# A change to a kernel

A Trainium2 kernel in raw Bass. Each change is traced through the code before it is run; then its result is given, and at the end why.

## The inputs

From the reference program:

~~~python
kernel_name = 'mk_decoder_postln_d2_seqx_r8_2d2056'
~~~

The reference program's inputs, by name, type and shape:

~~~text
x: float32 [2, 512, 128]
ctx_768: float32 [2, 77, 96]
mask_BxS_bf1: bool [2, 512]
mask_BxS2_bf1: bool [2, 77]
L0_attn_w_attn: float32 [128, 384]
L0_attn_w_proj: float32 [128, 128]
L0_xattn_Wq: float32 [128, 128]
L0_xattn_Wk: float32 [96, 128]
L0_xattn_Wv: float32 [96, 128]
L0_xattn_W_film_in: float32 [128, 256]
L0_xattn_b_film_in: float32 [256]
L0_xattn_W_film_out: float32 [128, 256]
L0_xattn_b_film_out: float32 [256]
L0_xattn_g_norm_in: float32 [128]
L0_xattn_b_norm_in: float32 [128]
L0_xattn_g_norm_out: float32 [128]
L0_xattn_b_norm_out: float32 [128]
L0_xattn_g_ffn: float32 [128]
L0_xattn_b_ffn: float32 [128]
L0_xattn_W1: float32 [128, 512]
L0_xattn_b1: float32 [512]
L0_xattn_W2: float32 [512, 128]
L0_xattn_b2: float32 [128]
L0_xattn_log_dt: float32 [128]
L0_xattn_A_re: float32 [128, 64]
L0_xattn_A_im: float32 [128, 64]
L0_xattn_C_re: float32 [128, 64]
L0_xattn_C_im: float32 [128, 64]
L0_xattn_D_skip: float32 [128]
L0_xattn_mod_gate: float32 []
L0_ffn_sim_matrix: float32 [128, 16]
L0_ffn_gates: float32 [16]
L0_ffn_q_proj: float32 [16, 128, 64]
L0_ffn_k_proj: float32 [16, 128, 64]
L0_ffn_v_proj: float32 [16, 128, 64]
L0_ffn_o_proj: float32 [16, 64, 128]
L1_attn_Wq: float32 [64, 128]
L1_attn_Wk: float32 [64, 128]
L1_attn_Wv: float32 [64, 128]
L1_attn_Qc: float32 [8, 64, 64]
L1_attn_Vc: float32 [8, 64, 128]
L1_attn_Wa_w: float32 [512, 128]
L1_attn_Wa_b: float32 [512]
L1_attn_Wo: float32 [128, 1024]
L1_attn_gamma: float32 [128]
L1_attn_beta: float32 [128]
L1_xattn_Wq: float32 [128, 128]
L1_xattn_bq: float32 [128]
L1_xattn_Wk: float32 [96, 128]
L1_xattn_bk: float32 [128]
L1_xattn_Wv: float32 [96, 128]
L1_xattn_bv: float32 [128]
L1_xattn_Wo: float32 [128, 128]
L1_xattn_bo: float32 [128]
L1_ffn_Wg: float32 [128, 16]
L1_ffn_W1: float32 [16, 128, 256]
L1_ffn_b1: float32 [16, 256]
L1_ffn_W11: float32 [16, 128, 256]
L1_ffn_b11: float32 [16, 256]
L1_ffn_W2: float32 [16, 256, 128]
L1_ffn_b2: float32 [16, 128]
L1_ffn_Ws1: float32 [128, 512]
L1_ffn_bs1: float32 [512]
L1_ffn_Ws11: float32 [128, 512]
L1_ffn_bs11: float32 [512]
L1_ffn_Ws2: float32 [512, 128]
L1_ffn_bs2: float32 [128]
~~~

## The kernel

This version passes the check below. Parts that the changes do not touch are left out, as marked.

~~~python
from contextlib import ExitStack
import numpy as np
import concourse.bass as bass
from concourse import mybir
F32 = mybir.dt.float32
BF16 = mybir.dt.bfloat16
U8 = mybir.dt.uint8
U32 = mybir.dt.uint32
ALU = mybir.AluOpType
ACT = mybir.ActivationFunctionType
AX = mybir.AxisListType
P = 128
B, T, C = 2, 512, 128
NT = B * T // P
HT = NT // B
BANKS = 8
F32R = mybir.dt.float32r
VERY_LOW = -3.0e38
def spread(ap, axis, shape):
    return ap.unsqueeze(axis).broadcast_to(shape)
# ... lines 21 to 24 left out
        ins = pe.matmul(out, weights[w], data[d], start=(start and n == 0),
                        stop=(stop and n == 2), **kw)
# ... lines 27 to 33 left out
        self.eng, self.sem, self.n = eng, sem, start
    def mark(self, ins):
        ins.then_inc(self.sem, 1)
        self.n += 1
    def wait(self):
        self.eng.wait_ge(self.sem, self.n)
# ... lines 40 to 44 left out
        self.ps, self.filled, self.drained, self.use = ps, filled, drained, use
# ... lines 46 to 48 left out
    def ready(self, eng):
        eng.wait_ge(self.filled, self.use)
    def taken(self, eng):
        eng.wait_ge(self.drained, self.use)
class Ring:
    def __init__(self, core):
        self.core, self.uses = core, [0] * BANKS
# ... lines 56 to 68 left out
        self.filled = [self.sem(f"bank{k}_filled") for k in range(BANKS)]
        self.drained = [self.sem(f"bank{k}_drained") for k in range(BANKS)]
        self.ring = Ring(self)
# ... lines 72 to 78 left out
    def sem(self, name):
        return self.ctx.enter_context(self.nc.semaphore(name))
# ... lines 81 to 95 left out
        for group, dst, src in self.to_load:
# ... lines 97 to 104 left out
        self.core, self.at, self.end = core, at, end
# ... lines 106 to 112 left out
        self.core.tiles[name] = self(name, shape, dt)
# ... lines 114 to 116 left out
        self.core = core
# ... lines 118 to 127 left out
        self.core = core
# ... lines 129 to 137 left out
    def dve(self, dve, step, src, dst, eps=1e-5, ready=None):
        k = self.on_dve % 2
        self.on_dve += 1
        var, root, square = self.var[:, k], self.root[:, k], self.square[:, k]
        for i in range(HT):
            step.mark(dve.bn_stats(self.stats[:, k, i], src[:, i]))
        step.wait()
        for i in range(HT):
            step.mark(dve.bn_aggr(self.mean_var[:, k, i], self.stats[:, k, i]))
        step.wait()
        dve.tensor_scalar(var, self.mean_var[:, k, :, 1], eps, None, ALU.add).then_inc(self.variance_ready, 1)
        dve.wait_ge(self.root_ready, self.on_dve)
        step(dve.tensor_tensor(square, root, root, ALU.mult))
        step(dve.scalar_tensor_tensor(square, square, -0.5, var, ALU.mult, ALU.mult))
        step(dve.scalar_tensor_tensor(root, square, 1.5, root, ALU.add, ALU.mult))
        for i in range(HT):
            ins = dve.tensor_scalar(dst[:, i], src[:, i], self.mean_var[:, k, i, 0:1], root[:, i:i + 1],
                                    ALU.subtract, ALU.mult)
            if ready is None:
                step.mark(ins)
            else:
                ins.then_inc(ready, 1)
# ... lines 160 to 162 left out
    def act(self, act, step):
        k = self.on_act % 2
        self.on_act += 1
        act.wait_ge(self.variance_ready, self.on_act)
        step(act.activation(self.log[:, k], self.var[:, k], ACT.Ln))
        act.activation(self.root[:, k], self.log[:, k], ACT.Exp, scale=-0.5).then_inc(self.root_ready, 1)
# ... lines 169 to 173 left out
def load_all(core, x):
# ... lines 175 to 192 left out
    core.ident16, core.bias16 = (core.tile(n, [P, P], BF16) for n in ("ident16", "bias16"))
    core.size = core.tile("x_size", [P, NT + NE])
    core.gates = core.nc.dram_tensor("ea_gates", [NE, B, T], F32, kind="Internal").ap()
    core.rounded, core.w_split = core.sem("ea_operands_rounded"), core.sem("ea_weights_split")
    named = [p for p in plan if p[0] != "x"]
    for group, name, shape, dt, _ in named:
        if name in KEPT:
            core.resident(name, shape or list(io[name].shape), dt)
    core.experts_at = core.room("experts_room", EXPERTS_ROOM, core.experts)
    core.first_at = core.room("first_room", FIRST_ROOM, core.early)
    core.first = Region(core, core.first_at, core.first_at + FIRST_ROOM)
    for group, name, shape, dt, _ in named:
# ... lines 205 to 210 left out
    core.to_load_first = [p for p in plan if p[0] == "ssk"]
    core.to_load = [p for p in plan if p[0] != "ssk"]
def load_waves(core, waves, experts):
    io = core.io
    core.waves_to_load = send(core, [("kernel_dft", whole(waves.resident(n, [P, LT, T])), io[n].rearrange("(l p) f -> p l f", p=P))
                for n in ("cos_lag", "sin_lag")])
    experts.resident("w_qkv", list(io["w_qkv"].shape))
    experts.resident("w_o", [P, NE // 2, P])
    core.experts_to_load = send(core, [("ea", whole(core.tiles["w_qkv"]), io["w_qkv"]),
                ("ea", whole(core.tiles["w_o"]), io["w_o"].rearrange("(j e) d c -> (e d) j c", e=2))])
def whole(tile):
    return tile[tuple(slice(None) for _ in tile.shape)]
def late(core, plan, group, name, shape=None, dt=F32, src=None):
# ... lines 224 to 240 left out
    plan.append(("em", whole(core.tiles["em_causal"]), io["causal"]))
    core.slots = core.nc.dram_tensor("em_slots", [SLOTS * P, ROW], F32, kind="Internal").ap()
    core.results = core.nc.dram_tensor("em_results", [(2 * NT + SLOTS) * P, P], F32, kind="Internal").ap()
    core.pool_dma = [core.sem(f"em_pool_dma{n}_landed") for n in range(NT)]
# ... lines 245 to 250 left out
            plan.append(("em", core.tiles[name][:, units], io[name][:, units]))
# ... lines 252 to 254 left out
    for group, _, _ in plan:
        counts[group] = counts.get(group, 0) + 16
    for group, n in counts.items():
        core.loaded[group] = (core.sem(f"{group}_loaded"), n)
    return plan
def linear_attention(core, sb, kernel, x, out):
    H, D = 16, C // 16
    STRIPS, SH = 4, 4
    SW = P // STRIPS
    DIAG = SW + D
    def sem(name):
        return core.sem("lin_" + name)
# ... lines 267 to 270 left out
    qT = sb("lin_qT", [P, NT, P])
# ... lines 272 to 275 left out
    ones = sb("lin_ones", [P, P])
# ... lines 277 to 279 left out
    exp_of = sb("lin_exp_of", [P, 2, 512])
    relu_of = sb("lin_relu_of", [P, 2, 512])
    q_strip = sb("lin_q_strip", [P, 2, SH, P])
    scores = sb("lin_scores", [P, 2, STRIPS, SH, P])
# ... lines 284 to 286 left out
    features = []
# ... lines 288 to 300 left out
    for stage, g in order():
        plan += [f"{n[:2]}{g}{n[2:]}" if stage == "features" else f"{n}{g}" for n in stage_banks[stage]]
    ring = core.ring.plan(plan, range(STRIPS, BANKS - 1))
    running = core.bank[BANKS - 1][:, 0:2 * P]
    scored = core.banks[:, 0:STRIPS, :].rearrange("p r (j t) -> p r j t", j=SH)
    pads_ready = sem("pads_ready")
    elu_exp = sem("elu_exp")
    k_rows_relu = sem("k_rows_relu")
    elu_done = sem("elu_done")
    v_ready = sem("v_ready")
    heads_ready = sem("heads_ready")
    strip_ready = sem("strip_ready")
    scores_ready, scores_masked = sem("scores_ready"), sem("scores_masked")
# ... lines 314 to 318 left out
    def half(b):
        return slice(HT * b, HT * b + HT)
# ... lines 321 to 324 left out
    def tensor(pe):
        core.wait_loaded(pe, "x", "lin")
        def project_features(b):
# ... lines 328 to 337 left out
            for half in range(2):
                s = ring[f"ks{b}{half}"]
                s.claim(pe)
                for i in range(2):
                    ins = pe.matmul(s.ps[:, 2 * i * P:2 * (i + 1) * P], xT[:, 2 * half + i], w_attn[:, P:3 * P],
                                    start=True, stop=True)
                ins.then_inc(s.filled, 1)
        def score(g):
            pe.wait_ge(elu_done, 4 * (g // HT) + 2)
            pe.wait_ge(strip_ready, g + 1)
            if g:
                pe.wait_ge(scores_masked, g)
            for r in range(STRIPS):
                pe.matmul(core.bank[r][:, :], kT[strip(r), g], q_strip[strip(r), g % 2], start=True,
                          stop=True).then_inc(scores_ready, 1)
        def gather(g):
# ... lines 354 to 356 left out
            if g == 0:
                pe.wait_ge(pads_ready, 5)
            pe.wait_ge(v_ready, g // 2 + 1)
            ring[f"ks{g // HT}{g % HT // 2}"].taken(pe)
            pe.wait_ge(elu_done, 4 * (g // HT) + 4)
            if not last:
                if g == HT:
                    pe.wait_ge(state_ready, HT - 1)
                pe.matmul(running[:, 0:P], k_rows[:, g], v_diagonal(g), start=first, stop=False,
                          skip_group_check=True)
                pe.matmul(running[:, P:2 * P], k_rows[:, g], ones[:, :], start=False, stop=True,
# ... lines 368 to 390 left out
    def scalar(act):
        def features_of(b):
            s = ring[f"xT{b}"]
            s.ready(act)
            act.copy(xT[:, :], s.ps[:, :]).then_inc(s.drained, 1)
            if b == 0:
                load_exp_and_log(act)
            for n in range(4 * b, 4 * b + 4):
                name, _, _ = features[n]
                s = ring[name]
                s.ready(act)
                if n >= 2:
                    act.wait_ge(elu_done, n - 1)
                src = s.ps[:, :]
                if name[1] == "s":
                    src = s.ps[:, :].rearrange("p (i n) -> p i n", i=2)[:, :, 0:P]
                w = 512 if name[1] != "s" else 2 * P
                act.activation(exp_of[:, n % 2, 0:w], src, ACT.Exp).then_inc(elu_exp, 1)
                ins = act.activation(relu_of[:, n % 2, 0:w], src, ACT.Relu)
                if name[1] != "s":
                    ins.then_inc(s.drained, 1)
                else:
                    ins.then_inc(k_rows_relu, 1)
                    act.wait_ge(pads_ready, 2)
                    g = HT * b + 2 * (int(name[3]))
                    for i in range(2):
                        ins = act.copy(v_diagonal(g + i),
                                       s.ps[:, (2 * i + 1) * P:(2 * i + 2) * P].rearrange(
# ... lines 419 to 425 stand in the diff
            pool.wait_ge(pads_ready, 2)
            pool.memset(diagonal(one_pad[:, :]), 1.0).then_inc(pads_ready, 1)
# ... lines 428 to 440 stand in the diff
            dve.tensor_reduce(strip_head[:, :], head_of[:, :].rearrange("p (r j) -> p j r", r=STRIPS), AX.X,
# ... lines 442 to 445 left out
            step.wait()
        def features_of(b):
            for n in range(4 * b, 4 * b + 4):
                name, dst, _ = features[n]
                dve.wait_ge(elu_exp, n + 1)
                if name[1] != "s":
                    ring[name].taken(dve)
                    w = 512
                else:
                    dve.wait_ge(k_rows_relu, 2 * b + n % 4 - 1)
                    w = 2 * P
                dve.scalar_tensor_tensor(dst, exp_of[:, n % 2, 0:w].rearrange("p (a c) -> p a c", c=P), 1.0,
                                         relu_of[:, n % 2, 0:w].rearrange("p (a c) -> p a c", c=P),
                                         ALU.min, ALU.add).then_inc(elu_done, 1)
        def mask(g):
            dve.wait_ge(scores_ready, STRIPS * (g + 1))
            if g >= 2:
                ring[f"y{g - 2}"].ready(dve)
            dve.tensor_tensor(scores[:, g % 2].rearrange("p r j t -> p (r j) t"),
                              scored.rearrange("p r j t -> p (r j) t"),
                              spread(causal[:, :], 1, [P, H, P]), ALU.mult).then_inc(scores_masked, 1)
# ... lines 467 to 488 left out
        def norm(b):
# ... lines 490 to 493 left out
NMODE, HD2, G = 64, 32, 77
LA, LB = 32, 16
# ... lines 496 to 499 left out
class StateSpaceKernel:
    def __init__(self, core, region):
        def sb(name, shape, dt=F32):
            return region("ssk_" + name, shape, dt)
        def sem(name):
            return core.sem("ssk_" + name)
        self.core, self.t = core, core.tiles
        self.wave = [sb(f"near_wave{n}", [P, P, LB]) for n in range(2)]
        self.angle = sb("far_angle", [P, P, LA])
# ... lines 509 to 511 left out
        self.small = [sb(f"small{n}", [P, P]) for n in range(10)]
        self.round = sb("round", [P, 1])
        self.far = self.t["far"]
# ... lines 515 to 522 left out
        self.fractions, self.sines = sem("fractions"), sem("sines")
        self.sizes = sem("sizes")
        self.weights_ready = sem("weights_ready")
        self.near_done, self.far_done = core.sem("near_done"), core.sem("far_done")
        self.taps_out, self.taps_in = core.sem("taps_out"), core.sem("taps_in")
    def half(self, n):
        return slice(n * P // 2, (n + 1) * P // 2)
    def turn_of(self, which, n):
        return 2 * (which == "far") + n + 1
# ... lines 532 to 535 left out
        for group, dst, src in self.core.to_load_first:
# ... lines 537 to 544 left out
    def small_waves(self, act):
        small, turn = self.small, float(2 * np.pi)
# ... lines 547 to 552 left out
    def near_turns(self, act, n):
        act.wait_ge(self.turn_ready, 1)
        for b in range(LB):
            act.activation(self.wave[n][:, :, b], self.turn[:, :], ACT.Identity, scale=float(b),
                           bias=self.t["ssk_phase"][:, 1 + n:2 + n]).then_inc(self.angles, 1)
    def far_turns(self, act):
        for a in range(LA):
            act.activation(self.angle[:, :, a], self.turn[:, :], ACT.Identity, scale=float(LB * a),
                           bias=self.t["ssk_phase"][:, 0:1]).then_inc(self.angles, 1)
    def wholes(self, act, which, n):
        act.wait_ge(self.round_ready, 1)
        act.wait_ge(self.angles, LB * (n + 1) if which == "near" else 2 * LB + LA)
        if which == "far":
            act.wait_ge(self.fractions, self.turn_of("near", n))
        act.activation(self.whole[n], self.flat(which, n), ACT.Identity, bias=self.round[:, 0:1]
                       ).then_inc(self.whole_ready, 1)
    def fraction(self, dve, which, n):
        dve.wait_ge(self.whole_ready, self.turn_of(which, n))
# ... lines 571 to 573 left out
    def sine(self, act, which, n):
        x = self.flat(which, n)
        act.wait_ge(self.fractions, self.turn_of(which, n))
        act.activation(x, x, ACT.Sin, scale=-float(2 * np.pi)).then_inc(self.sines, 1)
    def near_sizes_of(self, act):
        act.wait_ge(self.z_ready, 1)
        for b in range(LB):
            act.activation(self.near[:, :, b], self.zr[:, :], ACT.Exp, scale=float(b)).then_inc(self.sizes, 1)
    def far_sizes_of(self, act, lags):
        act.wait_ge(self.fractions, self.turn_of("far", 1))
        for a in lags:
            act.activation(self.far[:, :, a], self.zr[:, :], ACT.Exp, scale=float(LB * a)
                           ).then_inc(self.sizes, 1)
    def turns(self, dve, step):
        are, aim = self.t["modes"][:, 0], self.t["modes"][:, 1]
        turn, small = self.turn[:, :], self.small
        self.core.wait_loaded(dve, "ssk")
        dve.wait_ge(self.dt_ready, 1)
        dve.tensor_tensor(self.zr[:, :], self.dt[:, :], are, ALU.mult).then_inc(self.z_ready, 1)
# ... lines 593 to 596 left out
        dve.tensor_tensor(small[1][:, :], turn, small[4][:, :], ALU.subtract).then_inc(self.small_fraction, 1)
    def steps_to_weights(self, dve, step):
# ... lines 599 to 601 left out
        th, sin, half, em, cm, re, im, nr, ni, q = (self.small[n][:, :] for n in (0, 2, 3, 4, 5, 6, 7, 8, 9, 1))
# ... lines 603 to 609 left out
        step(dve.tensor_tensor(nr, cre, re, ALU.mult))
        step(dve.tensor_tensor(q, cim, im, ALU.mult))
        step(dve.tensor_tensor(nr, nr, q, ALU.subtract))
# ... lines 613 to 625 stand in the diff
        dve.scalar_tensor_tensor(cm, cm, 2.0, re, ALU.mult, ALU.mult).then_inc(self.weights_ready, 1)
        step(dve.tensor_tensor(em, ni, are, ALU.mult))
# ... lines 628 to 634 stand in the diff
        pool.wait_ge(self.weights_ready, 2)
        pool.wait_ge(self.sines, self.turn_of("near", 1))
# ... lines 637 to 640 left out
        step.wait()
        for d in parts:
            w = [x[:, d] for x in self.wave]
            step.mark(pool.tensor_tensor(w[0], w[0], w[1], ALU.add))
        step.wait()
# ... lines 646 to 660 stand in the diff
                                self.near[:, 32 * j + d], start=True, stop=True, skip_group_check=True)
# ... lines 662 to 671 left out
def cross_attention_ssm(core, x, x_ready, out):
    nc = core.nc
    t = core.tiles
    H = 4
    sb, late = core.first, core.tail
    def sem(name):
        return core.sem("xa_" + name)
    ident = t["ident"]
    rows = {n: t["rows"][:, a:b] for n, (a, b) in core.rows.items()}
    bias = {n: t["cols"][:, a:b] for n, (a, b) in core.cols.items()}
    xT = sb("xa_xT", [P, HT, P])
# ... lines 683 to 689 stand in the diff
    left = sb("xa_left", [P, 2, H, G])
    top = sb("xa_top", [P, 2, 4, H, 8])
    prob = sb("xa_prob", [P, 2, H, G])
    total = sb("xa_total", [P, 2, H])
# ... lines 694 to 699 stand in the diff
        late.resident(name, [P, LT, P])
    meanT = late("xa_meanT", [G, NT, P])
    cT = late("xa_cT", [P, NT, P])
    film = late("xa_film", [P, NT, 4, P])
# ... lines 704 to 714 left out
    ring = core.ring.plan(plan, range(6))
# ... lines 716 to 725 left out
    ring.update(core.ring.plan([n for stage, b in order[2:] for n in work[b][stage]], (3, 4, 5, 6, 0, 1, 2, 7)))
    consts_ready, ones_ready = sem("consts_ready"), sem("ones_ready")
    selected, shifted = sem("selected"), sem("shifted")
    exps = sem("exps")
    mean_ready = sem("mean_ready")
# ... lines 731 to 737 stand in the diff
    part_ready, y_ready = sem("part_ready"), sem("y_ready")
# ... lines 739 to 741 left out
    def half(b):
        return slice(HT * b, HT * b + HT)
# ... lines 744 to 749 left out
    def tensor(pe):
        def consts():
# ... lines 752 to 765 left out
            pe.matmul(s.ps[:, :], ones[:, :], t["film_bias"][:, :], start=True, stop=True).then_inc(s.filled, 1)
        def queries(b):
# ... lines 768 to 777 left out
        def score(g):
# ... lines 779 to 788 stand in the diff
            s.claim(pe)
            for n, name in enumerate(("g_ffn", "b_ffn")):
                ins = pe.matmul(s.ps[:, n:n + 1], rows[name][0:1, :], ones[:, 0:1], start=True, stop=True,
# ... lines 792 to 800 left out
        def kernel_of():
            core.wait_loaded(pe, "kernel_dft")
            pe.wait_ge(core.kernel.taps_in, 16)
# ... lines 804 to 811 left out
        def mean_of(b):
# ... lines 813 to 816 left out
                ins = pe.transpose(s.ps[0:G, i * P:(i + 1) * P], mean[:, HT * b + i], ident[:, :])
# ... lines 818 to 823 stand in the diff
            pe.matmul(s.ps[:, :], v[:, b], meanT[:, half(b)], start=True, stop=True).then_inc(s.filled, 1)
            s.taken(pe)
# ... lines 826 to 833 stand in the diff
            for name, w in ((f"xr{b}", t["cos_half"]), (f"xi{b}", t["sin_half"])):
# ... lines 835 to 881 left out
    def scalar(act, step):
        def move(name, dst, src=None):
            s = ring[name]
            s.ready(act)
            act.copy(dst, s.ps[:, :] if src is None else src(s)).then_inc(s.drained, 1)
        def values():
            move("values", v[:, :, :], lambda s: s.ps[0:G, 0:B * P])
# ... lines 889 to 900 stand in the diff
            if b == 0:
                ring["b1"].taken(act)
            for j in range(4):
                s = ring[f"up{b}{j}"]
                s.ready(act)
                act.activation(up[:, j, half(b)], s.ps[:, :].rearrange("p (i t) -> p i t", i=HT), ACT.Gelu,
                               bias=b1[:, j:j + 1]).then_inc(s.drained, 1)
        def taps():
            move("taps", lags[:, :, :], lambda s: s.ps[:, :].rearrange("p (d b) -> p b d", b=LB))
        def columns_of():
            move("norm_cols", norm_cols[:, :], lambda s: s.ps[:, 0:2])
            ring["norm_cols"].taken(act)
            act.mul(w1[:, :], t["xa_w1"][:, :], norm_cols[:, 0:1]).then_inc(w1_ready, 1)
# ... lines 914 to 919 left out
        def round_experts():
            core.wait_loaded(act, "ea_small", "ea")
            act.copy(core.ident16[:, :], ident[:, :]).then_inc(core.rounded, 1)
# ... lines 923 to 931 stand in the diff
            if g >= 2:
                pool.wait_ge(mean_ready, g - 1)
            pool.tensor_tensor(prob[:, k], score[:, k], spread(top[:, k, 0, :, 0], 2, [P, H, G]),
                               ALU.subtract).then_inc(shifted, 1)
        def weigh(g):
# ... lines 937 to 940 left out
        def average(g):
# ... lines 942 to 946 left out
        def scale(b):
            hb = half(b)
            filmed(pool, b)
            pool.wait_ge(normed, b + 1)
            step(pool.tensor_tensor(u[:, hb], u[:, hb], film[:, hb, 0], ALU.mult))
            pool.tensor_tensor(u[:, hb], u[:, hb], film[:, hb, 1], ALU.add).then_inc(u_ready, 1)
        def skip(b):
# ... lines 954 to 958 left out
            pool.tensor_tensor(film[:, hb, 3], film[:, hb, 3], x[:, hb], ALU.add).then_inc(carried_ready, 1)
# ... lines 960 to 965 left out
        def move_bias(b):
            pool.wait_ge(x_ready, HT * (b + 1))
            pool.tensor_tensor(x_bias[:, half(b)], x[:, half(b)], spread(rows["b_out"], 1, [P, HT, P]),
                               ALU.add).then_inc(x_bias_ready, 1)
        def split_experts(n):
# ... lines 971 to 996 stand in the diff
                    if r:
                        dve.wait_ge(step.sem, step.n - (H - 1))
                    step.mark(dve.max(top[:, k, r, hh], src[:, k, hh]))
                for hh in range(H):
                    dve.wait_ge(step.sem, step.n - (H - 1))
# ... lines 1002 to 1016 left out
        def film_of(b):
            for g in range(HT * b, HT * b + HT):
                s = ring[f"film{g}"]
                s.ready(dve)
                dve.scalar_tensor_tensor(film[:, g].rearrange("p k c -> p (k c)"), s.ps[:, :],
                                         rows["mod_gate"],
                                         film_const[:, :, :, :].rearrange("p o k c -> p (o k c)"),
                                         ALU.mult, ALU.add).then_inc(s.drained, 1)
        def scale(b):
            hb = half(b)
            filmed(dve, b)
            dve.wait_ge(normed, b + 1)
            step(dve.tensor_tensor(u[:, hb], u[:, hb], film[:, hb, 0], ALU.mult))
            dve.tensor_tensor(u[:, hb], u[:, hb], film[:, hb, 1], ALU.add).then_inc(u_ready, 1)
# ... lines 1031 to 1044 left out
        def combine(b):
            dve.wait_ge(part_ready, 2 * b + 2)
            dve.tensor_tensor(yr[:, :], part[0][:, :], part[1][:, :], ALU.subtract).then_inc(y_ready, 1)
# ... lines 1048 to 1051 left out
        def modulate(b):
# ... lines 1053 to 1061 left out
            dve.tensor_tensor(xt[:, hb], xt[:, hb], film[:, hb, 3], ALU.add).then_inc(xt_ready, 1)
# ... lines 1063 to 1065 left out
        def finish(b):
# ... lines 1067 to 1074 left out
            step.wait()
# ... lines 1076 to 1084 left out
        def setup():
# ... lines 1086 to 1088 left out
            for b in range(B):
# ... lines 1090 to 1098 stand in the diff
            s = ring["consts"]
            s.ready(dve)
            const = s.ps[:, :].rearrange("p (o k c) -> p o k c", o=2, k=2)
            step.mark(dve.tensor_scalar(film_const[:, :, 0], const[:, :, 0], rows["mod_gate"], 1.0, ALU.mult,
                                        ALU.add))
            dve.tensor_scalar(film_const[:, :, 1], const[:, :, 1], rows["mod_gate"], None, ALU.mult
                              ).then_inc(s.drained, 1)
            s.taken(dve)
            step.wait()
        def move_b1():
            s = ring["b1"]
            s.ready(dve)
            dve.tensor_tensor(b1[:, :], s.ps[:, 0:4], bias["xa_b1"], ALU.add).then_inc(s.drained, 1)
        def begin():
            dve.memset(ones[:, :], 1.0).then_inc(ones_ready, 1)
# ... lines 1114 to 1117 left out
def first_layers(core, x, mid, out):
    nc = core.nc
    lin_at = core.first.end - LIN_ROOM
    core.tail = Region(core, lin_at, core.first.end)
    experts = Region(core, core.experts_at, core.experts_at + EXPERTS_ROOM)
    kernel = core.kernel = StateSpaceKernel(core, experts)
# ... lines 1124 to 1126 left out
    core.w_high, core.w_low = (high_and_low(f"w_qkv_{n}", [P, NE // 2, 3 * HD], F32R) for n in ("high", "low"))
    lin = linear_attention(core, Region(core, lin_at, core.first.end), kernel, x, mid)
    ssm = cross_attention_ssm(core, mid, lin["ready"], out)
    assert core.first.at <= lin_at
    with nc.Block() as block:
        @block.sync
        def _(sp):
            core.issue_loads(sp)
            sp.wait_ge(kernel.near_done, 4)
# ... lines 1136 to 1142 stand in the diff
        def _(pe):
            one, two = lin["tensor"](pe), ssm["tensor"](pe)
            for stage, g in lin["order"]():
# ... lines 1146 to 1148 left out
            for g in range(HT):
                two["score"](g)
            two["queries"](1)
            two["taps"]()
            two["columns"]()
            two["score"](4)
            two["mean"](0)
            two["film"](0)
            two["score"](5)
            two["kernel"]()
            two["score"](6)
            two["forth"](0)
            two["score"](7)
            two["back"](0)
            two["mean"](1)
            two["film"](1)
            two["up"](0)
# ... lines 1166 to 1172 left out
        def _(act):
            step = core.steps(act, "act")
            one, two = lin["scalar"](act), ssm["scalar"](act, step)
# ... lines 1176 to 1181 left out
            for n in range(2):
                kernel.near_turns(act, n)
                kernel.wholes(act, "near", n)
            kernel.far_turns(act)
# ... lines 1186 to 1192 stand in the diff
                    kernel.sine(act, which, n)
            load_exp_and_log(act)
            kernel.far_sizes_of(act, range(0, LA // 2))
# ... lines 1196 to 1215 stand in the diff
            core.norm.act(act, step)
            two["context"](1)
            two["turned"](0)
# ... lines 1219 to 1225 left out
            for _ in range(2 * B - 1):
                core.norm.act(act, step)
            core.keep("act", step)
# ... lines 1229 to 1246 stand in the diff
                if g + 1 == HT:
                    two["shift"](HT)
            two["skip"](1)
# ... lines 1250 to 1257 left out
        def _(dve):
            step = core.steps(dve, "dve")
            one, two = lin["vector"](dve, step), ssm["vector"](dve, step)
            kernel.turns(dve, step)
            one["heads"]()
# ... lines 1263 to 1275 stand in the diff
                elif g in (4, 5):
# ... lines 1277 to 1290 stand in the diff
            two["select"](2)
# ... lines 1292 to 1294 left out
            two["b1"]()
# ... lines 1296 to 1302 stand in the diff
            two["invert"](5)
# ... lines 1304 to 1318 left out
            step.wait()
            core.keep("dve", step)
NE, HD = 16, 64
def expert_attention(core, x, out):
    nc = core.nc
    t = core.tiles
    with ExitStack() as ctx:
        def sb(name, shape, dt=F32):
            return core.tile("ea_" + name, shape, dt, ctx)
        def sem(name):
            return ctx.enter_context(nc.semaphore("ea_" + name))
        ident = t["ident"]
        rows = {n: t["rows"][:, a:b] for n, (a, b) in core.rows.items()}
# ... lines 1332 to 1338 left out
        ones = sb("ones", [P, P])
# ... lines 1340 to 1343 left out
        scale = sb("scale", [P, NT, NE])
# ... lines 1345 to 1358 left out
        qT, kT = sb("qT", [HD, NT, P]), sb("kT", [HD, NT, P])
# ... lines 1360 to 1368 left out
        ring = core.ring.plan(["xT0", "size", "xT1", "logit"], range(4, BANKS))
# ... lines 1370 to 1387 left out
        def half(b):
            return slice(HT * b, HT * b + HT)
# ... lines 1390 to 1779 left out
NP = NH // 2
# ... lines 1781 to 1783 left out
BEFORE, WHOLE, AFTER, OWN, NSC = 0, NB, NB + 1, 2 * NB + 1, 3 * NB + 1
# ... lines 1785 to 1788 left out
        def sb(name, shape, dt=F32):
            return core.tile("ga_" + name, shape, dt, ctx)
        def sem(name):
            return ctx.enter_context(nc.semaphore("ga_" + name))
        ident = t["ident"]
        rows = {n: t["rows"][:, a:b] for n, (a, b) in core.rows.items()}
# ... lines 1795 to 1802 left out
        ones = sb("ones", [P, P])
# ... lines 1804 to 1813 left out
        scale_log, scale = two("scale_log", NP, NSC), sb("scale", [P, 3, NP, NSC])
        k_rows = two("k_rows", NP, P)
        scores = two("scores", 2, NP, P)
# ... lines 1817 to 1837 left out
        ring = core.ring.plan(plan, range(BANKS))
# ... lines 1839 to 1854 left out
        def half(b):
            return slice(HT * b, HT * b + HT)
# ... lines 1857 to 2280 left out
def cross_attention(core, x, out):
    nc = core.nc
    t = core.tiles
    H, D = 16, C // 16
    CLAMP = 10000.0
    AHEAD = 4
    STRIPS, SH = 4, 4
    SW = P // STRIPS
    with ExitStack() as ctx:
        def sb(name, shape, dt=F32):
            return core.tile("ca_" + name, shape, dt, ctx)
        def sem(name):
            return ctx.enter_context(nc.semaphore("ca_" + name))
        ident = t["ident"]
        rows = {n: t["rows"][:, a:b] for n, (a, b) in core.rows.items()}
        bias = {n: t["cols"][:, a:b] for n, (a, b) in core.cols.items()}
        xT = sb("xT", [P, NT, P])
        qT = sb("qT", [P, NT, P])
# ... lines 2299 to 2324 left out
        ring = core.ring.plan(plan, range(STRIPS, BANKS))
        core.slots_cleared = core.sem("slots_cleared")
# ... lines 2327 to 2331 left out
        shifted, exps = sem("shifted"), sem("exps")
        x_bias_ready = sem("x_bias_ready")
        def half(b):
            return slice(HT * b, HT * b + HT)
# ... lines 2336 to 2551 left out
HE = 256
# ... lines 2553 to 2560 left out
def expert_mlp(core, x, out):
    nc = core.nc
    t = core.tiles
    with ExitStack() as ctx:
        def sb(name, shape, dt=F32):
            return core.tile("em_" + name, shape, dt, ctx)
        def sem(name):
            return ctx.enter_context(nc.semaphore("em_" + name))
        ident = t["ident"]
        rows = {n: t["rows"][:, a:b] for n, (a, b) in core.rows.items()}
# ... lines 2571 to 2575 left out
        ones = sb("ones", [P, P])
# ... lines 2577 to 2603 left out
        NS, NW, NY = 4, 3, NT
# ... lines 2605 to 2607 left out
        weights = sb("weights", [P, NW, 2, HE])
# ... lines 2609 to 2628 left out
        ring = core.ring.plan(plan, range(BANKS))
        ones_ready = sem("ones_ready")
        shifted, exps = sem("shifted"), sem("exps")
# ... lines 2632 to 2639 left out
        weights_ready = [sem(f"weights{k}_ready") for k in range(2)]
        back_loaded = [sem(f"back{b}_loaded") for b in range(B)]
        def half(b):
            return slice(HT * b, HT * b + HT)
# ... lines 2644 to 2987 left out
                def move(n):
                    s = ring[f"down{n}"]
                    s.ready(dve)
                    if n >= NY:
                        stored(dve, n - NY)
                    dve.tensor_copy(y_slot[:, n % NY], s.ps[:, 0:P]).then_inc(s.drained, 1)
# ... lines 2994 to 3036 left out
    for n, _ in names:
# ... lines 3038 to 3042 left out
        core = Core(nc, ctx, io)
        core.result, core.stored = out, core.sem("stored")
        core.norm = Norm(core)
        core.rows, core.cols = places(ROWS, ROW_SIZE, P), places(COLS, COL_SIZE, 1)
# ... lines 3047 to 3136 left out
~~~

## The check

Each version is built for the chip and then run in the instruction-level simulator with its race detector on. The run must end, and the outputs must be finite and agree with the reference within bounds. A version can fail by a data race, a semaphore race, a deadlock, NaN or inf, wrong values, a read of memory that it has not written, or a refusal by the build. The simulator fills memory that was never written with NaN and refuses most reads of bytes that still belong to an earlier tile.

## Change 1, to the kernel above

~~~diff
--- before.py
+++ after.py
@@ -419,7 +419,7 @@
                                            "p (r j d) -> p r j d", r=STRIPS, j=SH))
                         ins.then_inc(v_ready if i == 0 else s.drained, 1)
         return {"features": features_of}
-    def gpsimd(pool):
+    def gpsimd(pool, step):
         def pads():
             pool.memset(v_pad[:, :, :, :], 0.0).then_inc(pads_ready, 1)
             pool.memset(one_pad[:, :], 0.0).then_inc(pads_ready, 1)
@@ -428,13 +428,28 @@
             pool.memset(ones[:, :], 1.0).then_inc(pads_ready, 1)
             pool.memset(tiny[:, :], 1e-6).then_inc(pads_ready, 1)
             pool.wait_ge(heads_ready, 1)
+        def features_of(b):
+            for n in range(4 * b, 4 * b + 4):
+                name, dst, _ = features[n]
+                pool.wait_ge(elu_exp, n + 1)
+                if name[1] != "s":
+                    ring[name].taken(pool)
+                    w = 512
+                else:
+                    pool.wait_ge(k_rows_relu, 2 * b + n % 4 - 1)
+                    w = 2 * P
+                e = exp_of[:, n % 2, 0:w]
+                step(pool.tensor_scalar(e, e, 1.0, None, ALU.min))
+                pool.tensor_tensor(dst, e.rearrange("p (a c) -> p a c", c=P),
+                                   relu_of[:, n % 2, 0:w].rearrange("p (a c) -> p a c", c=P),
+                                   ALU.add).then_inc(elu_done, 1)
         def strips(g):
             pool.wait_ge(elu_done, 4 * (g // HT) + 1)
             if g >= 2:
                 pool.wait_ge(scores_ready, STRIPS * (g - 1))
             pool.tensor_tensor(q_strip[:, g % 2], spread(qT[:, g], 1, [P, SH, P]),
                                spread(strip_head[:, :], 2, [P, SH, P]), ALU.mult).then_inc(strip_ready, 1)
-        return {"pads": pads, "strips": strips}
+        return {"pads": pads, "strips": strips, "features": features_of}
     def vector(dve, step):
         def heads():
             core.wait_loaded(dve, "x", "lin")
@@ -613,13 +628,16 @@
         step(dve.tensor_tensor(ni, cre, im, ALU.mult))
         step(dve.tensor_tensor(q, cim, re, ALU.mult))
         step(dve.tensor_tensor(ni, ni, q, ALU.add))
-    def weights(self, dve, step):
+    def sizes_inverted(self, dve, step):
         are, aim = (self.t["modes"][:, n] for n in (0, 1))
-        em, cm, re, im, nr, ni, q = (self.small[n][:, :] for n in (4, 5, 6, 7, 8, 9, 1))
+        re, im = (self.small[n][:, :] for n in (6, 7))
         step(dve.tensor_tensor(re, are, are, ALU.mult))
         step(dve.tensor_tensor(im, aim, aim, ALU.mult))
         step(dve.tensor_tensor(re, re, im, ALU.add))
         step(dve.reciprocal(re, re))
+    def weights(self, dve, step):
+        are, aim = (self.t["modes"][:, n] for n in (0, 1))
+        em, cm, re, nr, ni, q = (self.small[n][:, :] for n in (4, 5, 6, 8, 9, 1))
         step(dve.tensor_tensor(cm, nr, are, ALU.mult))
         step(dve.tensor_tensor(q, ni, aim, ALU.mult))
         step(dve.tensor_tensor(cm, cm, q, ALU.add))
@@ -628,7 +646,6 @@
         step(dve.tensor_tensor(q, nr, aim, ALU.mult))
         step(dve.tensor_tensor(em, em, q, ALU.subtract))
         dve.scalar_tensor_tensor(em, em, 2.0, re, ALU.mult, ALU.mult).then_inc(self.weights_ready, 1)
-        dve.wait_ge(self.weights_ready, 2)
     def near_product(self, pool, step):
         parts = [slice(32 * j, 32 * j + 32) for j in range(4)]
         shape = [P, 32, LB]
@@ -646,15 +663,16 @@
         pool.wait_ge(self.sizes, LB)
         for d in parts:
             pool.tensor_tensor(self.near[:, d], self.wave[0][:, d], self.near[:, d], ALU.mult).then_inc(self.near_done, 1)
-    def far_product(self, dve, n):
-        dve.wait_ge(self.sines, self.turn_of("far", n))
-        dve.wait_ge(self.sizes, LB + LA)
-        far = self.far[:, self.half(n)]
-        dve.tensor_tensor(far, self.angle[:, self.half(n)], far, ALU.mult).then_inc(self.far_done, 1)
+    def far_product(self, pool):
+        pool.wait_ge(self.sines, self.turn_of("far", 1))
+        pool.wait_ge(self.sizes, LB + LA)
+        for j in range(8):
+            d = slice(16 * j, 16 * j + 16)
+            pool.tensor_tensor(self.far[:, d], self.angle[:, d], self.far[:, d], ALU.mult).then_inc(self.far_done, 1)
     def multiply(self, pe, slot):
         slot.claim(pe)
         pe.wait_ge(self.near_done, 4)
-        pe.wait_ge(self.far_done, 2)
+        pe.wait_ge(self.far_done, 8)
         for d in range(P // 4):
             for j in range(4):
                 ins = pe.matmul(slot.ps[32 * j:32 * j + LA, d * LB:(d + 1) * LB], self.far[:, 32 * j + d],
@@ -683,7 +701,7 @@
     qT = sb("xa_qT", [P, HT, P])
     k_wide = sb("xa_k_wide", [P, B, H, G])
     v = sb("xa_v", [G, B, P])
-    mask_bias = sb("xa_mask_bias", [P, B, G])
+    mask_row = sb("xa_mask_row", [1, B, G])
     text_weight = sb("xa_text_weight", [P, NT])
     ones = sb("xa_ones", [1, P])
     score = sb("xa_score", [P, 2, H, G])
@@ -694,6 +712,7 @@
     mean = sb("xa_mean", [P, NT, G])
     u = sb("xa_u", [P, NT, P])
     film_const = sb("xa_film_const", [P, 2, 2, P])
+    film_row = film_const[0:1].rearrange("p o k c -> p (o k c)")
     norm_cols = sb("xa_norm_cols", [P, 2])
     b1 = sb("xa_b1_moved", [P, 4])
     for name in ("taps", "kernel_re", "kernel_im"):
@@ -731,7 +750,7 @@
     weighed, total_ready = sem("weighed"), sem("total_ready")
     w1_ready = sem("w1_ready")
     carried_ready = sem("carried_ready")
-    normed = sem("normed")
+    unit_ready, normed = sem("unit_ready"), sem("normed")
     u_ready = sem("u_ready")
     x_bias_ready = sem("x_bias_ready")
     skip_ready = sem("skip_ready")
@@ -779,10 +798,11 @@
             ring[f"q{g // HT}"].taken(pe)
             if g == 0:
                 ring["keys"].taken(pe)
-                pe.wait_ge(consts_ready, 1)
+                pe.wait_ge(consts_ready, 2)
             s = ring[f"s{g}"]
             s.claim(pe)
-            pe.matmul(s.ps[:, 0:H * G], qT[:, g % HT], k_wide[:, g // HT], start=True,
+            pe.matmul(s.ps[:, 0:H * G], qT[:, g % HT], k_wide[:, g // HT], start=True, stop=False)
+            pe.matmul(s.ps[:, 0:H * G], ones[:, :], spread(mask_row[0:1, g // HT], 1, [1, H, G]), start=False,
                       stop=True).then_inc(s.filled, 1)
         def columns_of():
             s = ring["norm_cols"]
@@ -818,6 +838,7 @@
             ins.then_inc(s.filled, 1)
         def film_of(b):
             ring["values"].taken(pe)
+            ring["consts"].taken(pe)
             ring[f"meanT{b}"].taken(pe)
             s = ring[f"c{b}"]
             s.claim(pe)
@@ -826,8 +847,10 @@
             for g in range(HT * b, HT * b + HT):
                 s = ring[f"film{g}"]
                 s.claim(pe)
-                pe.matmul(s.ps[:, :], cT[:, g], t["xa_wfilm"][:, :], start=True,
-                          stop=True).then_inc(s.filled, 1)
+                ins = pe.matmul(s.ps[:, :], cT[:, g], t["xa_wfilm"][:, :], start=True, stop=(b == 1))
+                if b == 0:
+                    ins = pe.matmul(s.ps[:, :], ones[:, :], film_row, start=False, stop=True)
+                ins.then_inc(s.filled, 1)
         def forth(b):
             core.wait_loaded(pe, "dft")
             pe.wait_ge(u_ready, b + 1)
@@ -889,12 +912,24 @@
         def queries(b):
             move(f"xT{b}", xT[:, :])
             move(f"q{b}", qT[:, :])
+        def scores(g):
+            if g >= 2:
+                act.wait_ge(shifted, g - 1)
+            move(f"s{g}", score[:, g % 2], lambda s: s.ps[:, 0:H * G].rearrange("p (h g) -> p h g", h=H))
         def exp(g):
             act.wait_ge(shifted, g + 1)
             act.activation(prob[:, g % 2], prob[:, g % 2], ACT.Exp).then_inc(exps, 1)
         def context(b):
             move(f"meanT{b}", meanT[:, half(b)], lambda s: s.ps[0:G, :])
-            move(f"c{b}", cT[:, half(b)])
+            if b:
+                move("c1", cT[:, half(1)])
+            else:
+                s = ring["c0"]
+                s.ready(act)
+                act.mul(cT[:, half(0)], s.ps[:, :], rows["mod_gate"]).then_inc(s.drained, 1)
+        def film_of(b):
+            for g in range(HT * b, HT * b + HT):
+                move(f"film{g}", film[:, g].rearrange("p k c -> p (k c)"))
         def turned(b):
             move(f"hT{b}", hT[:, half(b)])
         def gelu(b):
@@ -923,9 +958,14 @@
             act.copy(core.bias16[:, :], t["causal_bias"][:, :]).then_inc(core.rounded, 1)
             for n in range(3):
                 act.copy(columns(core.w_high, n), columns(t["w_qkv"], 3 + n)).then_inc(core.rounded, 1)
-        return {"values": values, "queries": queries, "exp": exp, "context": context, "turned": turned, "gelu": gelu,
+        return {"values": values, "queries": queries, "scores": scores, "exp": exp, "context": context, "film": film_of, "turned": turned, "gelu": gelu,
                 "taps": taps, "columns": columns_of, "kernel": kernel_of, "round": round_experts}
     def gpsimd(pool, step):
+        def affine(b):
+            pool.wait_ge(unit_ready, HT * (b + 1))
+            step(pool.tensor_tensor(u[:, half(b)], u[:, half(b)], spread(rows["g_in"], 1, [P, HT, P]), ALU.mult))
+            pool.tensor_tensor(u[:, half(b)], u[:, half(b)], spread(rows["b_in"], 1, [P, HT, P]),
+                               ALU.add).then_inc(normed, 1)
         def shift(g):
             k = g % 2
             pool.wait_ge(selected, g + 1)
@@ -971,26 +1011,15 @@
             pool.wait_ge(core.rounded, n + 3)
             low_part(pool, columns(core.w_low, n), columns(t["w_qkv"], 3 + n), columns(core.w_high, n)
                      ).then_inc(core.w_split, 1)
-        return {"shift": shift, "weigh": weigh, "average": average, "scale": scale, "skip": skip, "bias": move_bias,
+        return {"affine": affine, "shift": shift, "weigh": weigh, "average": average, "scale": scale, "skip": skip, "bias": move_bias,
                 "add_bias": add_bias, "split": split_experts}
     def vector(dve, step):
         def norm_in(b):
             dve.wait_ge(x_ready, HT * (b + 1))
-            core.norm.dve(dve, step, x[:, half(b)], u[:, half(b)])
-            step.wait()
-            step(dve.tensor_tensor(u[:, half(b)], u[:, half(b)], spread(rows["g_in"], 1, [P, HT, P]),
-                                   ALU.mult))
-            dve.tensor_tensor(u[:, half(b)], u[:, half(b)], spread(rows["b_in"], 1, [P, HT, P]),
-                              ALU.add).then_inc(normed, 1)
+            core.norm.dve(dve, step, x[:, half(b)], u[:, half(b)], ready=unit_ready)
         def select(g):
             k = g % 2
-            s = ring[f"s{g}"]
-            s.ready(dve)
-            if g >= 2:
-                dve.wait_ge(shifted, g - 1)
-            dve.tensor_tensor(score[:, k], s.ps[:, 0:H * G].rearrange("p (h g) -> p h g", h=H),
-                              spread(mask_bias[:, g // HT], 1, [P, H, G]), ALU.add).then_inc(s.drained, 1)
-            s.taken(dve)
+            ring[f"s{g}"].taken(dve)
             for r in range(K_TOP // 8):
                 src = left if r else score
                 for hh in range(H):
@@ -1090,9 +1119,9 @@
                 dve.tensor_tensor(k_wide[:, b], spread(s.ps[:, b * G:(b + 1) * G], 1, [P, H, G]),
                                   spread(t["head4_of"][:, :], 2, [P, H, G]), ALU.mult
                                   ).then_inc(consts_ready if b else s.drained, 1)
-            step(dve.tensor_copy(mask_bias[:, :, :], t["mask_ctx"][:, :, :]))
-            step.mark(dve.tensor_scalar(mask_bias[:, :, :], mask_bias[:, :, :], 1.0, -VERY_LOW, ALU.subtract,
-                                        ALU.mult))
+            step(dve.tensor_copy(mask_row[:, :, :], t["mask_ctx"][0:1, :, :]))
+            dve.tensor_scalar(mask_row[:, :, :], mask_row[:, :, :], 1.0, -VERY_LOW, ALU.subtract,
+                              ALU.mult).then_inc(consts_ready, 1)
             step(dve.tensor_copy(text_weight[:, :], t["mask_text"][:, :]))
             step.mark(dve.tensor_scalar(text_weight[:, :], text_weight[:, :], 1.0 / H, None, ALU.mult))
             step.mark(dve.memset(total[:, :, :], 0.0))
@@ -1136,7 +1165,7 @@
             for group, dst, src in core.waves_to_load:
                 sp.dma_start(dst, src).then_inc(core.loaded[group][0], 16)
             ssm["sync"](sp)
-            sp.wait_ge(kernel.far_done, 2)
+            sp.wait_ge(kernel.far_done, 8)
             for group, dst, src in core.experts_to_load:
                 sp.dma_start(dst, src).then_inc(core.loaded[group][0], 16)
         @block.tensor
@@ -1186,7 +1215,6 @@
             for n in range(2):
                 kernel.wholes(act, "far", n)
             kernel.near_sizes_of(act)
-            core.norm.act(act, step)
             kernel.load_waves(act)
             for which in ("near", "far"):
                 for n in range(2):
@@ -1196,20 +1224,30 @@
             core.norm.act(act, step)
             kernel.far_sizes_of(act, range(LA // 2, LA))
             core.norm.act(act, step)
+            core.norm.act(act, step)
             two["values"]()
             two["queries"](0)
+            two["scores"](0)
+            two["scores"](1)
+            two["queries"](1)
             two["exp"](0)
-            two["queries"](1)
+            two["scores"](2)
             two["exp"](1)
+            two["scores"](3)
             two["taps"]()
             two["columns"]()
             two["exp"](2)
+            two["scores"](4)
             two["exp"](3)
+            two["scores"](5)
             two["context"](0)
             core.norm.act(act, step)
+            two["film"](0)
             two["exp"](4)
+            two["scores"](6)
             two["kernel"]()
             two["exp"](5)
+            two["scores"](7)
             two["exp"](6)
             two["round"]()
             two["exp"](7)
@@ -1229,18 +1267,23 @@
         @block.gpsimd
         def _(pool):
             step = core.steps(pool, "pool")
-            one, two = lin["gpsimd"](pool), ssm["gpsimd"](pool, step)
+            one, two = lin["gpsimd"](pool, step), ssm["gpsimd"](pool, step)
             kernel.constants(pool)
             one["pads"]()
             for g in range(NT):
                 one["strips"](g)
+                if g == 1:
+                    one["features"](1)
             kernel.near_product(pool, step)
+            kernel.far_product(pool)
+            two["affine"](0)
             two["shift"](0)
             for g in range(NT):
                 two["weigh"](g)
                 if g == HT:
                     two["scale"](0)
                     two["skip"](0)
+                    two["affine"](1)
                 if g + 1 < NT and g + 1 != HT:
                     two["shift"](g + 1)
                 two["average"](g)
@@ -1263,13 +1306,15 @@
             kernel.steps_to_weights(dve, step)
             one["features"](0)
             one["mask"](0)
-            kernel.weights(dve, step)
-            one["features"](1)
             two["begin"]()
             for g in range(NT):
                 one["carry"](g)
                 if g + 1 < NT:
                     one["mask"](g + 1)
+                if g == 0:
+                    kernel.sizes_inverted(dve, step)
+                elif g == 1:
+                    kernel.weights(dve, step)
                 one["divide"](g)
                 if g in (1, 2):
                     kernel.fraction(dve, "near", g - 1)
@@ -1277,14 +1322,12 @@
                     kernel.fraction(dve, "far", g - 4)
                 if g:
                     one["add"](g - 1)
-                if g == 5:
+                if g == 6:
                     one["norm"](0)
             one["add"](NT - 1)
             one["norm"](1)
             two["setup"]()
             two["norm_in"](0)
-            for n in range(2):
-                kernel.far_product(dve, n)
             two["select"](0)
             two["select"](1)
             two["invert"](0)
@@ -1296,7 +1339,6 @@
             two["invert"](3)
             two["select"](4)
             two["norm_in"](1)
-            two["film"](0)
             two["select"](5)
             two["invert"](4)
             two["select"](6)
~~~

### Trace

1. Hunks in order.
- Lin gpsimd: takes `step`, gains `features_of(b)` (`exp_of`, `relu_of`, `elu_exp`, `k_rows_relu`, `elu_done`).
- Kernel object: `weights` is split into `sizes_inverted` and `weights`, and its final wait on `weights_ready` goes. `far_product` moves to Pool in eight slices, and `far_done` thresholds become 8.
- `mask_bias` becomes `mask_row` [1,B,G], added by a second matmul. `consts_ready` threshold becomes 2.
- `film_row` is partition 0 of `film_const`. PE adds it for b == 0, and ACT scales `cT` half 0 and evacuates film0..3.
- ACT gains `scores(g)`, which evacuates s0..s7. DVE `select` now waits `taken`.
- The affine part of `norm_in` moves to Pool, with `unit_ready`.
- Call orders change on ACT, Pool and DVE. The PE call list is not in the diff.

2. Mask operand. `mask_row` is written by `tensor_copy(mask_row, t["mask_ctx"][0:1])` under `step`, then scaled with `.then_inc(consts_ready, 1)`. The k_wide b=1 write gives 1 and this gives 2, both from DVE. PE waits for 2 before score(0). The rhs [1,4,77] and lhsT [1,128] share one partition row, the output is 308 columns in one bank, and flags are start then accumulate. Values are 0 or -3e38, finite in fp32. Closed by `pe.wait_ge(consts_ready, 2)`.

3. `film_row`. Two DVE writes fill `film_const`: one marks `step`, the other increments consts' `drained`. PE waits `ring["consts"].taken(pe)`, which covers the second and, before it on DVE, the first. The first is also covered by `step.wait()` in setup, ahead of select(0), and meanT0 depends on selected through Pool's shift and average. Arithmetic: (c·gate)W + const equals the old gate·(cW) + const. `act.mul` with a [P,1] scale matches the form already used in `columns_of`. The operands hold.

4. Lin features on Pool. For n=4..7 Pool waits `elu_exp` 5..8, does min in place under `step`, then adds and increments `elu_done`. Can Pool's n=4 increment land before DVE's n=3 increment? ACT n=4 waits for `elu_done` only up to 3, and Pool n=4 waits for `elu_exp` ≥ 5 and q1's `drained`. ACT n=5 waits `elu_done` ≥ 4, which either engine's increment could supply. PE order would exclude this if gather(0) (wait 4) or score(1) (wait `scores_masked` 1) comes before features 1. `order()` is left out, so this is a possible semaphore race, not shown.

5. Weights. `sizes_inverted` leaves 1/|a|² in small[6]. `weights` reads 6, 8, 9 and writes 5, 1, 4, with every intermediate stepped. The removed DVE wait guarded no later DVE user, and Pool has its own `pool.wait_ge(self.weights_ready, 2)`. DVE reaches weights at g=1, and Pool reaches near_product after strips(7). No cycle there.

6. First norm moved on ACT. ACT now does the far sines before norm.act 1. They wait for fractions 3 and 4, which DVE gives at g=4 and 5, and DVE's norm(0) now sits at g==6. This is consistent. Three norm.act calls remain before `values`, matching norm(0), norm(1) and norm_in(0).

7. far_product: Pool waits sines 4 and sizes 16+32=48. Slices of 16 times 8 cover 128, giving 8 increments, matching PE's and SP's 8. It writes `far` in place, and PE reads after 8.

8. New ACT evacuations against PE order. ACT now runs values, queries(0), scores(0), scores(1), queries(1), exp(0), scores(2), exp(1), scores(3), taps, columns, exp(2), scores(4), exp(3), scores(5), context(0), norm, film(0). PE runs score 0..3, queries(1), taps, columns, score(4), mean(0), film(0), score(5). First trips: scores(0) and (1) need s0 and s1; queries(1) needs PE past score(3), whose banks come from earlier uses whose plan is partly left out. scores(4) needs PE score(4), after columns, and ACT has done taps and columns by then.

9. The next trip is scores(5). Its `move("s5", ...)` begins with `s.ready(act)`, so ACT waits until PE has run score(5). Does PE reach score(5) without ACT passing this point? Before score(5) PE runs film(0), which says `ring[f"meanT{b}"].taken(pe)` with b=0: it waits for the `drained` of meanT0's bank at that use. The move of meanT0 is ACT's `move(f"meanT{b}", meanT[:, half(b)], ...)`, the first line of `context(0)`. ACT issues context(0) after scores(5).

10. Could that drain come from elsewhere? meanT0 is filled only in PE's mean(0), immediately before film(0), and the printed evacuation is the move in context. `taken` waits for that use's count, so an earlier drain of the same bank cannot satisfy it. ACT's stream is in order, so context(0) cannot overtake the waiting s5 copy. The old kernel had DVE's select(5) evacuate s5, and ACT reached context(0) directly after exp(3). The cycle is therefore new: ACT scores(5) → PE score(5) → PE film(0) → ACT context(0) → ACT scores(5).

11. Do the others stall too? DVE select(4) can finish from s4, then norm_in(1) waits `root_ready` from ACT's fourth norm.act, which is after context(0). Pool at g=4 waits `unit_ready` 8 in affine(1). Nothing outside the cycle can release it.

12. Score buffer reuse: scores(g) waits `shifted` ≥ g-1, so shift(g-2) has read score[g%2]. That wait follows `selected` g-1. The body of `weigh` is left out, so whether it also reads `score` is not shown.

13. Weighing. The two-engine `elu_done` count is a possible earlier race resting on the unseen `order()`. The ACT/PE cycle at s5 and meanT0 rests wholly on printed lines and holds on every schedule. The forecast is that the run stops with ACT waiting for s5 filled and PE waiting for meanT0 drained.

Verdict before the run: it deadlocks (chance of passing: 3 in 100).

### Result

The version failed with a semaphore race.

~~~text
SemaphoreRace: Pool (I-1499) increments semaphore 152:lin_elu_done from 4 to 5 and is not ordered after Activation (I-1180)'s wait for it >= 4, which can be met by DVE (I-1769) (incremented it to 4) and also by this update: on hardware the wait may pass after either.
~~~

## Trying a fix

The message says that Pool's I-1499 takes `lin_elu_done` from 4 to 5 unordered after Activation's wait for 4, which DVE's I-1769 may also meet. Steps 4 and 13 named this race, and steps 9 to 11 the separate s5/meanT0 deadlock. Pool's `features_of` lacks a wait for DVE's four increments; `context(0)` and `film(0)` must precede `scores(5)`. `scores(6)` likewise stands before `kernel`, against PE's order.

~~~diff
--- before.py
+++ after.py
@@ -430,4 +430,5 @@
             pool.wait_ge(heads_ready, 1)
         def features_of(b):
+            pool.wait_ge(elu_done, 4 * b)
             for n in range(4 * b, 4 * b + 4):
                 name, dst, _ = features[n]
@@ -1240,11 +1241,11 @@
             two["scores"](4)
             two["exp"](3)
-            two["scores"](5)
             two["context"](0)
             core.norm.act(act, step)
             two["film"](0)
+            two["scores"](5)
             two["exp"](4)
+            two["kernel"]()
             two["scores"](6)
-            two["kernel"]()
             two["exp"](5)
             two["scores"](7)
~~~

Pool's first increment now follows the four that Activation's wait counts, and DVE needs nothing from Pool's features to give them. On ACT, meanT0, c0 and film0 to film3 are drained before s5 is awaited, as PE fills them; the fourth norm needs only select(4), whose s4 is already copied. The left-out bank plan and stage order could still hide a cycle around queries(1), or a race in the new evacuations. Chance of passing: 72 in 100.

The patched version passed the check.

The run confirms that the patched version is free of the reported race and ends; it was not run on a chip. One wait, `pool.wait_ge(elu_done, 4 * b)`, cures the race but also holds back Pool's n=4 minimum, so that it can no longer overlap DVE's n=3. No run tested the move of `scores(5)` or the `kernel` swap alone. The swap follows PE's call order; whether the old place of `kernel` closed a second cycle rests on left-out lines of PE's `kernel_of`. The forecast's "needs only select(4)" leaves out a wait: norm_in(1) also waits for `x_ready`, whose increments are in left-out lines.

## Why change 1 failed

An increment that a wait did not count is safe when it is ordered after that wait, or after the increments that the wait counted. Pool's `elu_exp` wait gives neither order, since ACT posts that signal before its n=5 wait and after waiting only for `elu_done` 3, which does not include DVE's n=3. Before the change DVE made every increment in its own order, so the value 4 meant that n=3 was done.

On a chip, if Pool counted before DVE's n=3, ACT could overwrite `exp_of[:, 1]` and `relu_of[:, 1]` while DVE reads them. Whether PE's `order()` permits that is not printed, so harm is unclear and not run.

The trace in hindsight. Step 4 had the engines, the semaphore, n=5 and the value 4, and it asked a question that decides the case: an order that put DVE's n=3 increment before Pool's would have made the update safe. It left that open as "a possible semaphore race, not shown", and the checker found no such order. Step 13 then ranked the race below the s5 cycle, although the lin layer comes long before `scores(5)`, so the race is met first. Step 11 places Pool's stop in `affine(1)`, but `weigh(4)` and `scale(0)` stand before it in Pool's stream, and `exp(4)` and `film(0)` come after `scores(5)` on ACT. Pool may therefore stop earlier, depending on left-out lines; this does not change the cycle.

The cycle of steps 9 and 10 follows from the printed lines. No run of the failing version reached a report of it. The patched version lacks it: ACT's `two["context"](0)` and `two["film"](0)` now stand before `two["scores"](5)`.

To carry over. When part of a loop's work moves to another engine but keeps incrementing the same semaphore, check for each wait value whether every increment of the new engine that the wait does not count is ordered after that wait or after the increments it counts; if only a signal posted before the wait gates it, and nothing orders it after the counted increments, expect a semaphore race.
